# A change to a kernel

A Trainium2 kernel in Tile for eight cores. Each change is traced through the code before it is run; then its result is given, and at the end why.

## The reference

~~~python
import numpy as np
import jax
import jax.numpy as jnp
def _softmax(x, axis=-1):
    return jax.nn.softmax(x, axis=axis)
def _gelu(x):
    return jax.nn.gelu(x, approximate=True)
def _silu(x):
    return jax.nn.silu(x)
def _sigmoid(x):
    return jax.nn.sigmoid(x)
def _layernorm(x, axis=-1, eps=1e-05):
    m = jnp.mean(x, axis=axis, keepdims=True)
    v = jnp.var(x, axis=axis, keepdims=True)
    return (x - m) / jnp.sqrt(v + eps)
def _scatter_add(tgt, idx, src, axis=0):
    return tgt.at[idx].add(src)
def _segment_sum(src, seg, n):
    return jax.ops.segment_sum(src, seg, n)
kernel_name = 'mk_adj_preln_d1_adj_r2_cf4238'
def setup_float32(seed: int=0):
    np.random.seed(seed)
    _w = jnp.asarray
    def _rec_inputs():
        import jax
        import jax.numpy as jnp
        _gk = jax.random.key(0)
        x = -0.0002037 + 1 * jax.random.normal(jax.random.fold_in(_gk, 1), (5000, 128), jnp.float32)
        _a = jax.random.bernoulli(jax.random.fold_in(_gk, 2), 0.0004, (5000, 5000))
        _a = jnp.logical_or(_a, jnp.swapaxes(_a, -1, -2))
        _a = jnp.logical_or(_a, jnp.eye(5000, dtype=bool))
        _af = _a.astype(jnp.float32)
        adj = _af
        return (x, adj)
    x, adj = _rec_inputs()
    def _L0_gnn_setup():
        import jax, jax.numpy as jnp
        import numpy as np
        N = 5000
        F = 128
        C = 16
        AL = 0.1
        EPS = 1e-12
        key = jax.random.key(0)
        k1, k2, k3, k4 = jax.random.split(key, 4)
        A = (jax.random.uniform(k1, (N, N)) > 0.99).astype(jnp.float32)
        x = jax.random.normal(k2, (N, F), dtype=jnp.float32)
        h0 = jax.random.normal(k3, (N, F), dtype=jnp.float32)
        labels = jax.random.randint(k4, (N,), 0, C)
        y = jax.nn.one_hot(labels, C, dtype=jnp.float32)
        return {'input': x, 'A': A, 'h0': h0, 'y': y}
    _L0_gnn_all = _L0_gnn_setup()
    _L0_gnn_in = {k: v for k, v in _L0_gnn_all.items() if k in ('h0', 'y')}
    del _L0_gnn_all
    return {'x': x, 'adj': adj, 'L0_gnn_h0': _L0_gnn_in['h0'], 'L0_gnn_y': _L0_gnn_in['y']}
def reference_float32(x, adj, L0_gnn_h0, L0_gnn_y):
    import jax
    import jax.numpy as jnp
    def _L0_gnn_ref(input, A, h0, y):
        import jax, jax.numpy as jnp
        import numpy as np
        N = 5000
        F = 128
        C = 16
        AL = 0.1
        EPS = 1e-12
        adj = A * (y @ y.T)
        row_l1 = jnp.maximum(jnp.sum(jnp.abs(adj), axis=1, keepdims=True), EPS)
        adj = adj / row_l1
        support = adj @ input
        return (1.0 - AL) * support + AL * h0
    h = jnp.maximum(_layernorm(x, axis=-1), 0.0)
    x = x + _L0_gnn_ref(h, adj, L0_gnn_h0, L0_gnn_y)
    return x
_drawn_inputs = setup_float32
def setup_float32(seed=0):
    import zlib
    import numpy as np
    out = dict(_drawn_inputs(seed))
    spreads = {}
    factors = {}
    for name, (base, spread) in spreads.items():
        noise = np.random.default_rng([zlib.crc32(name.encode()), seed]).standard_normal(out[name].shape)
        drawn = base * np.exp(spread * noise) if base else spread * noise
        out[name] = jnp.asarray(drawn.astype(out[name].dtype))
    for name, factor in factors.items():
        out[name] = (out[name] * factor).astype(out[name].dtype)
    return out
def setup_inputs():
    return {k: jnp.asarray(v).astype(jnp.bfloat16) for k, v in setup_float32(0).items()}
def reference(**inputs):
    out = reference_float32(**{k: v.astype(jnp.float32) for k, v in inputs.items()})
    return jax.tree.map(lambda v: v.astype(jnp.bfloat16), out)
~~~

## The kernel

This version passes the check below.

~~~python
import concourse.bass as bass
import concourse.tile as tile
from concourse import mybir
from concourse.masks import make_identity
from concourse.replica_groups import (
    get_dma_mask_from_physical,
    logical_to_physical_core_id,
)
from concourse.libnrt import PhysicalAddress
BF = mybir.dt.bfloat16
F32 = mybir.dt.float32
U16 = mybir.dt.uint16
ALU = mybir.AluOpType
ACTF = mybir.ActivationFunctionType
ENG = mybir.EngineType
NC = 8
R = 625
B = 125
NB = 5
T = 40
F = 128
N = 5000
AL = 0.1
EPS_L1 = 1e-12
EPS_LN = 1e-5
SHARD = ("core_a", "core_b", "hbm")
GROUPS = ([0, 1], [2, 3], [4])
STEPS = (
    [(0, 0, 8), (0, 8, 8), (1, 0, 8), (1, 8, 8)]
    + [(0, 16, 8), (0, 24, 8), (0, 32, 8)]
    + [(1, 16, 8), (1, 24, 8), (1, 32, 8)]
    + [(2, 0, 16), (2, 16, 16), (2, 32, 8)]
)
CHUNKS = ((0, 4, 0, 256), (4, 4, 0, 256), (0, 3, 250, 375), (3, 3, 250, 375), (6, 2, 250, 375))
FOLD = (0, 1, 2, 3, 4, 5, 7, 8)
HA = 2
def input_shard_spec():
    return {
        "x": (SHARD, None),
        "adj": (SHARD, None),
        "L0_gnn_h0": (SHARD, None),
    }
def tile_cols(t):
    if t < 16:
        k, o, step = t // 8, t % 8 // 2 * 256 + t % 2, 2
    else:
        r, q = divmod(t - 16, 3)
        k = 2 + r // 3
        o, step = (r % 3 * 375 + q, 2) if q < 2 else (r % 3 * 375 + 250, 1)
    return k, o, o + 127 * step + 1, step
def kernel(tc, ins, outs):
    nc = tc.nc
    x, adj, h0, y = ins["x"], ins["adj"], ins["L0_gnn_h0"], ins["L0_gnn_y"]
    out = outs[0]
    groups = [list(range(NC))]
    with (
        tc.tile_pool(name="sb", bufs=1) as sb,
        tc.tile_pool(name="gs", bufs=3) as gs,
        tc.tile_pool(name="vs", bufs=9) as vs,
        tc.tile_pool(name="wk", bufs=3) as wk,
        tc.tile_pool(name="psa", bufs=1, space=bass.MemoryType.PSUM) as psa,
        tc.tile_pool(name="psg", bufs=5, space=bass.MemoryType.PSUM) as psg,
        tc.tile_pool(name="pso", bufs=1, space=bass.MemoryType.PSUM) as pso,
        tc.manual_schedule(
            engines={ENG.PE, ENG.DVE, ENG.Activation, ENG.SP, ENG.Pool}
        ),
    ):
        def rows(d, g):
            return d[g * 250 : min(R, (g + 1) * 250)].rearrange("(p b) c -> p b c", p=B)
        def rows01(d):
            return d[0:500].rearrange("(v p e) c -> p v (e c)", v=2, e=2)
        steps = STEPS
        last = len(steps) - 1
        xs = sb.tile([B, NB, F], BF, name="xs")
        nc.sync.dma_start(
            out=xs[:, 0:4].rearrange("p (v e) f -> p v (e f)", v=2), in_=rows01(x)
        )
        nc.scalar.dma_start(out=xs[:, 4:5], in_=rows(x, 2))
        pid = nc.sync.partition_id()
        yn = sb.tile([B, T, 16], BF, name="yn")
        yr = y[:, :].rearrange("(r i) c -> r i c", r=NC)
        nc.scalar.dma_start(
            out=yn[:, 0:16].rearrange("p (r e) c -> p r (e c)", e=2),
            in_=yr[:, 0:250].rearrange("r (p e) c -> p r (e c)", e=2),
        )
        yo = sb.tile([B, NB, 16], BF, name="yo")
        ym = y[bass.ds(pid * R, R), :]
        nc.sync.dma_start(out=yo[:, 0:2], in_=rows(ym, 0))
        y3 = yn[:, 16:T].rearrange("p (r q) c -> p r (q c)", q=3)
        A = [
            [
                [sb.tile([B, n * w + 8], BF, name=f"A{b}_{k}") for k, (_, n, _, w) in enumerate(CHUNKS)]
                for b in bl
            ]
            for bl in GROUPS
        ]
        for ag in A:
            for ab in ag:
                for a, (_, n, _, w) in zip(ab, CHUNKS):
                    nc.gpsimd.memset(a[:, n * w :], 0.0)
        def load_a(g, k):
            r0, n, c0, w = CHUNKS[k]
            for bi, ab in enumerate(A[g]):
                nc.sync.dma_start(
                    out=ab[k][:, 0 : n * w].rearrange("p (r i) -> p r i", i=w),
                    in_=rows(adj, g)[:, bi, :].rearrange("p (r i) -> p r i", i=R)[
                        :, r0 : r0 + n, c0 : c0 + w
                    ],
                )
        load_a(0, 0)
        for g in (1, 2):
            nc.sync.dma_start(out=yo[:, 2 * g : min(NB, 2 * g + 2)], in_=rows(ym, g))
        load_a(0, 1)
        nc.sync.dma_start(
            out=y3[:, :, 0:32],
            in_=yr[:, 250:500].rearrange("r (p e) c -> p r (e c)", e=2),
        )
        ident = sb.tile([128, 128], BF, name="ident")
        make_identity(nc, ident[:])
        epsb = sb.tile([B, 1], F32, name="epsb")
        nc.vector.memset(epsb[:], EPS_LN)
        zero = sb.tile([128, 512], BF, name="zero")
        nc.vector.memset(zero[:], 0.0)
        yz = sb.tile([128, 2, NB, 128], BF, name="yz")
        nc.vector.memset(yz[:], 0.0)
        yop = sb.tile([B, NB, 2, 32], BF, name="yop")
        nc.vector.memset(yop[:], 0.0)
        ones = sb.tile([B, 32], BF, name="ones")
        nc.vector.memset(ones[:], 1.0)
        sel = sb.tile([128, 1], BF, name="sel")
        nc.vector.memset(sel[:], 1.0 / 32.0)
        P = psa.tile([128, 2, 1024], BF, name="P")
        nc.vector.memset(P[:, 1].bitcast(F32), 0.0)
        sd = sb.tile([B, NB], F32, name="sd")
        nc.scalar.activation(sd[:, 0:1], epsb[:], ACTF.Sqrt)
        early = pso.tile([128, 1024], BF, name="acc")
        def warm(k, out=P[:, 0]):
            for _ in range(k):
                nc.tensor.matmul(
                    out.bitcast(F32),
                    lhsT=zero[:, 0:128],
                    rhs=zero[:],
                    start=True,
                    stop=True,
                )
        yT = sb.tile([128, 5, B], BF, name="yT")
        yf = yn[:].rearrange("p t c -> p (t c)")
        def make_yt(m0, m1, pt, copy):
            for m in range(m0, m1):
                nc.tensor.transpose(
                    pt[:, (m - m0) * 128 : (m - m0) * 128 + B],
                    yf[:, 128 * m : 128 * m + 128],
                    ident[:B, :B],
                )
            copy(
                yT[:, m0:m1],
                pt[:, 0 : (m1 - m0) * 128].rearrange("p (u w) -> p u w", w=128)[
                    :, :, 0:B
                ],
            )
        def pad_yo(b0, b1):
            for e in range(2):
                nc.gpsimd.tensor_copy(
                    yop[:, b0:b1, e, 16 * e : 16 * e + 16], yo[:, b0:b1]
                )
        def make_yz(b0, b1, copy, pt):
            for e in range(2):
                for b in range(b0, b1):
                    for k in range(4):
                        s = e * (b1 - b0) + b - b0
                        nc.tensor.matmul(
                            pt[32 * k : 32 * k + 32, s * 128 : s * 128 + B],
                            lhsT=yop[:, b, e, :],
                            rhs=ident[:B, :B],
                            is_transpose=True,
                            start=True,
                            stop=True,
                            tile_position=(0, 32 * k),
                        )
            return lambda: copy(
                yz[:, :, b0:b1, 0:B],
                pt[:, 0 : 2 * (b1 - b0) * 128].rearrange(
                    "p (e b w) -> p e b w", e=2, w=128
                )[:, :, :, 0:B],
            )
        own = [sb.tile([B, len(bl), F], BF, name=f"own{g}") for g, bl in enumerate(GROUPS)]
        recv = [
            sb.tile([B, NC, len(bl), F], BF, name=f"recv{g}")
            for g, bl in enumerate(GROUPS[:2])
        ]
        recv.append(nc.dram_tensor("recv2", [NC, B, F], BF))
        xh = sb.tile([B, NB, F], F32, name="xh")
        M = [
            sb.tile([B, T, len(bl), 128], BF, name=f"M{g}") for g, bl in enumerate(GROUPS)
        ]
        acc = [pso.tile([128, 512], F32, name="acc")] * 2
        ac0 = (0, 256, 0)
        Gs = {}
        Vs = {}
        def stage_g(c, dve=(), amid=None):
            g, t0, nt = steps[c]
            bl = GROUPS[g]
            n = len(bl)
            w = n * 128
            G = gs.tile([B, nt, w], BF, name="G")
            Gs[c] = G
            gp = [psg.tile([B, 512], F32, name="g") for _ in range(4)]
            for mm in range(nt // 8):
                for e in range(2):
                    for k in range(4):
                        i = 2 * mm + e
                        nc.tensor.matmul(
                            gp[k][:, i * w : (i + 1) * w],
                            lhsT=yT[32 * k : 32 * k + 32, t0 // 8 + mm, :],
                            rhs=yz[32 * k : 32 * k + 32, e, bl[0] : bl[0] + n, :],
                            start=True,
                            stop=True,
                            tile_position=(32 * k, 0),
                        )
            gv = G[:].rearrange("p (m k e) w -> p k m (e w)", k=4, e=2)
            for k in range(4):
                if amid and k == 2:
                    amid()
                cp = nc.vector.tensor_copy if k in dve else nc.scalar.copy
                cp(
                    gv[:, k],
                    gp[k][:, 0 : nt // 4 * w].rearrange("p (m ew) -> p m ew", ew=2 * w),
                )
        def stage_t(c, later=False, parts=1, between=None):
            g, t0, nt = steps[c]
            n = len(GROUPS[g])
            for bi in range(n):
                for tt in range(nt):
                    t = t0 + tt
                    k, ca, cb, cs = tile_cols(t)
                    sl = (tt * n + bi) * 64
                    for h in range(2):
                        p0, p1 = (0, 64) if h == 0 else (64, B)
                        nc.tensor.matmul(
                            P[:, h, sl : sl + p1 - p0],
                            lhsT=A[g][bi][k][p0:p1, ca:cb:cs],
                            rhs=ident[p0:p1, p0:p1],
                            is_transpose=True,
                            start=True,
                            stop=True,
                            tile_position=(64 * h, 0),
                        )
            for u in range(parts):
                ta, tb = nt * u // parts, nt * (u + 1) // parts
                if u:
                    between()
                nc.vector.tensor_tensor(
                    M[g][:, t0 + ta : t0 + tb].rearrange("p t b (h w) -> p (t b) h w", h=2),
                    P[:B, :, ta * n * 64 : tb * n * 64].rearrange("p h (s w) -> p s h w", w=64),
                    Gs[c][:, ta:tb].rearrange("p t (b h w) -> p (t b) h w", h=2, w=64),
                    ALU.mult,
                )
            if not later:
                stage_abs(c)
        def stage_abs(c):
            g, t0, nt = steps[c]
            ns = nt * len(GROUPS[g])
            m = M[g][:, t0 : t0 + nt]
            V = vs.tile([B, ns * 128], BF, name="V")
            Vs[c] = V
            nc.vector.tensor_scalar(
                V[:].bitcast(U16),
                m.rearrange("p t b w -> p (t b w)").bitcast(U16),
                0x7FFF,
                None,
                ALU.bitwise_and,
            )
            if folded(c):
                for u in range(4):
                    nc.gpsimd.tensor_tensor(
                        V[:, u * 256 : u * 256 + 256],
                        V[:, u * 256 : u * 256 + 256],
                        V[:, 1024 + u * 256 : 1280 + u * 256],
                        ALU.add,
                    )
        def folded(c):
            return c in FOLD
        def stage_ones(cs):
            n = len(GROUPS[steps[cs[0]][0]])
            w = n * 128
            aS = psg.tile([128, 512], F32, name="g")
            for c in cs:
                nt = steps[c][2] // 2 if folded(c) else steps[c][2]
                for t in range(nt):
                    nc.tensor.matmul(
                        aS[32 * (t % 4) : 32 * (t % 4) + 32, 0:w],
                        lhsT=ones[:],
                        rhs=Vs[c][:, t * w : (t + 1) * w],
                        start=c == cs[0] and t < 4,
                        stop=c == cs[-1] and t >= nt - 4,
                        tile_position=(0, 32 * (t % 4)),
                    )
            S = wk.tile([128, 2, 256], BF, name="S")
            nc.scalar.copy(S[:, 0, 0:w], aS[:, 0:w])
            nc.vector.tensor_tensor(S[:, 1, 0:w], aS[:, 0:w], S[:, 0, 0:w], ALU.subtract)
            return S
        def h_tile(t):
            if t < 16:
                return hall[0][:, t // 2, t % 2 * F : (t % 2 + 1) * F]
            r, q = divmod(t - 16, 3)
            return hall[1][:, r, q * F : (q + 1) * F]
        def stage_main(c):
            g, t0, nt = steps[c]
            n = len(GROUPS[g])
            if g == 2 and t0 == 0:
                acc.append(psg.tile([128, 512], F32, name="g"))
            for t in range(t0, t0 + nt):
                for bi in range(n):
                    a0 = ac0[g] + bi * F
                    nc.tensor.matmul(
                        acc[g][:, a0 : a0 + F],
                        lhsT=M[g][:, t, bi, :],
                        rhs=h_tile(t),
                        start=t == (16 if g == 1 else 0) and bi == 0,
                        stop=t == T - 1 and bi == n - 1,
                    )
        def sums(l1, S):
            for bi in range(2):
                for u in range(2):
                    nc.tensor.matmul(
                        l1[:, bi : bi + 1],
                        lhsT=S[:, u, bi * 128 : bi * 128 + 128],
                        rhs=sel[:],
                        start=u == 0,
                        stop=u == 1,
                    )
        def direct(l1, c):
            _, t0, nt = steps[c]
            for t in range(nt):
                nc.tensor.matmul(
                    l1[:, 0:1],
                    lhsT=Vs[c][:, t * 128 : t * 128 + 128],
                    rhs=ones[:, 0:1],
                    start=t0 + t == 0,
                    stop=t0 + t == T - 1,
                )
        def scales(g, l1, between=None):
            n = len(GROUPS[g])
            r = wk.tile([B, 2], F32, name="r")
            nc.vector.tensor_scalar(
                r[:, 0:n], l1[:B, 0:n], EPS_L1, 1.0 / (1.0 - AL), ALU.max, ALU.mult
            )
            if between:
                between()
            r2 = wk.tile([B, 2], F32, name="r2")
            nc.vector.reciprocal(r2[:, 0:n], r[:, 0:n])
            return r2
        def finish(g, sup, r2, engines):
            for bi, (b, eng) in enumerate(zip(GROUPS[g], engines)):
                src = sup[:B, ac0[g] + bi * F : ac0[g] + bi * F + F]
                if eng is nc.gpsimd:
                    t = wk.tile([B, F], F32, name="t")
                    nc.scalar.activation(t[:], src, ACTF.Copy, scale=r2[:, bi : bi + 1])
                    eng.tensor_tensor(own[g][:, bi, :], t[:], xh[:, b, :], ALU.add)
                    continue
                eng.scalar_tensor_tensor(
                    own[g][:, bi, :],
                    src,
                    r2[:, bi : bi + 1],
                    xh[:, b, :],
                    ALU.mult,
                    ALU.add,
                )
        def store(g):
            o = out[:, :].rearrange("(r i) f -> r i f", r=NC)[
                :, g * 250 : min(R, g * 250 + 250), :
            ]
            op = o.rearrange("r (p b) f -> p r b f", p=B)
            nc.sync.dma_start(out=op[:, 0], in_=own[g][:])
            if g < 2:
                nc.sync.dma_start(out=op[:, 1:NC], in_=recv[g][:, 1:NC])
            else:
                nc.sync.dma_start(
                    out=o[1:NC].rearrange("r i f -> r (i f)").rearrange("r (k w) -> r k w", k=16),
                    in_=recv[g][1:NC].rearrange("r i f -> r (i f)").rearrange("r (k w) -> r k w", k=16),
                )
        def gather():
            shared = [t[:] for t in recv]
            with tc.collective(
                replica_groups=groups, shared_outs=shared, sems=len(recv)
            ) as cc:
                for arm in tc.SwitchCoreId([ENG.Pool, ENG.SP], n=128):
                    rank = arm.logical % NC
                    root = arm.logical - rank
                    dst = PhysicalAddress.from_phys(logical_to_physical_core_id(root))
                    mask_from = lambda lg: get_dma_mask_from_physical(
                        logical_to_physical_core_id(lg), logical_to_physical_core_id(root)
                    )
                    if rank == 0:
                        cc.wait_entry_barrier(synchronizes=shared)
                        total = sum(
                            bin(mask_from(root + i)).count("1") for i in range(1, NC)
                        )
                        for g, sem in enumerate(cc.sems):
                            cc.wait_inc(sem, total, acquire=[recv[g][:]])
                            store(g)
                    else:
                        for g, sem in enumerate(cc.sems):
                            cc.remote_dma(
                                recv[g][:, rank] if g < 2 else recv[g][rank],
                                own[g][:] if g < 2 else own[g][:, 0],
                                remote_sem=sem,
                                pid=dst.pnc,
                                routing_id=arm.pa.rid,
                                dma_engine_mask=mask_from(arm.logical),
                            )
        hall = [
            sb.tile([B, NC, HA * F], BF, name="hall0"),
            sb.tile([B, NC, (NB - HA) * F], BF, name="hall1"),
        ]
        with tc.collective(
            replica_groups=groups, shared_outs=[h[:] for h in hall], sems=2
        ) as cc:
            st = sb.tile([B, NB, nc.vector.BN_STATS_DIM], F32, name="st")
            mv = sb.tile([B, NB, nc.vector.BN_AGGR_DIM], F32, name="mv")
            for q in range(NB):
                nc.vector.bn_stats(st[:, q, :], xs[:, q, :])
            for q in range(NB):
                nc.vector.bn_aggr(mv[:, q, :], st[:, q, :])
            rstd = sb.tile([B, NB], F32, name="rstd")
            nmr = sb.tile([B, NB], F32, name="nmr")
            nc.scalar.activation(sd[:], mv[:, :, 1], ACTF.Sqrt, bias=epsb[:])
            nc.vector.reciprocal(rstd[:], sd[:])
            nc.vector.scalar_tensor_tensor(
                nmr[:], mv[:, :, 0], -1.0, rstd[:], ALU.mult, ALU.mult
            )
            hl = [
                sb.tile([B, HA * F], BF, name="hl0"),
                sb.tile([B, (NB - HA) * F], BF, name="hl1"),
            ]
            lt = sb.tile([B, 3, F], F32, name="lt")
            def hl_of(q):
                return hl[0][:, q * F : (q + 1) * F] if q < HA else hl[1][:, (q - HA) * F : (q - HA + 1) * F]
            def ln_act(q):
                nc.scalar.activation(
                    hl_of(q),
                    xs[:, q, :],
                    ACTF.Relu,
                    bias=nmr[:, q : q + 1],
                    scale=rstd[:, q : q + 1],
                )
            def ln0(eng, q, i):
                eng.tensor_scalar(
                    lt[:, i], xs[:, q, :], mv[:, q, 0:1], mv[:, q, 0:1], ALU.max, ALU.subtract
                )
            def ln1(eng, q, i):
                eng.tensor_scalar(hl_of(q), lt[:, i], rstd[:, q : q + 1], None, ALU.mult)
            warm(7, early[:])
            make_yt(0, 2, psg.tile([128, 1024], BF, name="g"), nc.scalar.copy)
            pad_yo(0, 2)
            make_yz(0, 2, nc.vector.tensor_copy, early)()
            ln_act(0)
            ln_act(1)
            ln0(nc.vector, 2, 0)
            stage_g(0, dve=(1,))
            stage_t(0, later=True, parts=2, between=lambda: ln1(nc.vector, 2, 0))
            def exchange(i):
                inc = cc.remote_dma_broadcast_einops(
                    hall[i][:], hl[i][:], remote_sem=cc.sems[i], repeat="R p f -> S p R f"
                )
                cc.wait_inc(cc.sems[i], inc, acquire=[hall[i][:]])
            exchange(0)
            pad_yo(2, 5)
            ln0(nc.gpsimd, 3, 1)
            ln1(nc.gpsimd, 3, 1)
            ln0(nc.gpsimd, 4, 2)
            stage_g(1)
            make_yz(2, 5, nc.vector.tensor_copy, early)()
            stage_abs(0)
            stage_t(1)
            ln1(nc.gpsimd, 4, 2)
            exchange(1)
        seen = sb.tile([1, 2, 8], BF, name="seen")
        nc.sync.dma_start(out=seen[:, 0], in_=hl[0][0:1, HA * F - 8 :])
        load_a(1, 0)
        nc.sync.dma_start(
            out=y3[:, :, 32:48], in_=yr[:, 500:R].rearrange("r p c -> p r c")
        )
        load_a(1, 1)
        load_a(0, 2)
        load_a(0, 3)
        nc.sync.dma_start(out=seen[:, 1], in_=hl[1][0:1, (NB - HA) * F - 8 :])
        load_a(0, 4)
        hs = sb.tile([B, NB, F], BF, name="hs")
        nc.sync.dma_start(
            out=hs[:, 0:4].rearrange("p (v e) f -> p v (e f)", v=2), in_=rows01(h0)
        )
        nc.sync.dma_start(out=hs[:, 4:5], in_=rows(h0, 2))
        for k in (2, 3, 4):
            load_a(1, k)
        for k in range(5):
            load_a(2, k)
        stage_g(2)
        stage_main(0)
        def later_yt(m0, m1):
            make_yt(m0, m1, psg.tile([128, 1024], BF, name="g"), nc.scalar.copy)
        def l1_tile():
            return psg.tile([128, 512], F32, name="g")
        for c in range(2, last + 1):
            if c == last:
                l1 = l1_tile()
                direct(l1, 10)
                stage_t(c)
                nc.vector.scalar_tensor_tensor(
                    xh[:, 4], hs[:, 4], AL, xs[:, 4], ALU.mult, ALU.add
                )
            if c == 2:
                stage_g(c + 1, amid=lambda: later_yt(2, 3))
            elif c == 3:
                stage_g(c + 1, amid=lambda: later_yt(3, 5))
            elif c < last:
                stage_g(c + 1)
            if c == 9:
                l1 = l1_tile()
                sums(l1, S)
                r2 = scales(0, l1)
            if c == 11:
                l1 = l1_tile()
                sums(l1, S)
                r2 = scales(
                    1,
                    l1,
                    lambda: nc.vector.tensor_tensor(
                        sup[:, 256:], sup[:, 256:], acc[1][:, 256:], ALU.add
                    ),
                )
                finish(1, sup, r2, (nc.vector, nc.gpsimd))
            if c < last:
                stage_t(c, later=c == 10)
            if c == 8:
                S = stage_ones([0, 1, 4, 5, 6])
            if c == 10:
                S = stage_ones([2, 3, 7, 8, 9])
                stage_abs(c)
            if c in (7, 8):
                b = slice(2 * c - 14, 2 * c - 12)
                nc.vector.scalar_tensor_tensor(
                    xh[:, b], hs[:, b], AL, xs[:, b], ALU.mult, ALU.add
                )
            if c == 9:
                finish(0, sup, r2, (nc.vector, nc.gpsimd))
            stage_main(c - 1)
            if c == 7:
                sup = sb.tile([128, 512], F32, name="sup")
                nc.scalar.copy(sup[:], acc[0][:])
        direct(l1, last - 1)
        direct(l1, last)
        r2 = scales(2, l1)
        stage_main(last)
        finish(2, acc[2], r2, (nc.vector,))
        gather()
~~~

## The check

Each version is built for the chip and then run in the instruction-level simulator with its race detector on. The run must end, and the outputs must be finite and agree with the reference within bounds. A version can fail by a data race, a semaphore race, a deadlock, NaN or inf, wrong values, a read of memory that it has not written, or a refusal by the build. The simulator fills memory that was never written with NaN and refuses most reads of bytes that still belong to an earlier tile. Tile gives a tile its slot at its first write; tiles of one tag take their slots in the order in which the code first writes them, while other ready work may be reordered; a deadlock over slots is found when the kernel is built.

## Change 1, to the kernel above

~~~diff
--- before.py
+++ after.py
@@ -379,36 +379,33 @@
                     out=o[1:NC].rearrange("r i f -> r (i f)").rearrange("r (k w) -> r k w", k=16),
                     in_=recv[g][1:NC].rearrange("r i f -> r (i f)").rearrange("r (k w) -> r k w", k=16),
                 )
-        def gather():
-            shared = [t[:] for t in recv]
-            with tc.collective(
-                replica_groups=groups, shared_outs=shared, sems=len(recv)
-            ) as cc:
-                for arm in tc.SwitchCoreId([ENG.Pool, ENG.SP], n=128):
-                    rank = arm.logical % NC
-                    root = arm.logical - rank
-                    dst = PhysicalAddress.from_phys(logical_to_physical_core_id(root))
-                    mask_from = lambda lg: get_dma_mask_from_physical(
-                        logical_to_physical_core_id(lg), logical_to_physical_core_id(root)
+        def gather(cc, units):
+            for arm in tc.SwitchCoreId([ENG.Pool, ENG.SP], n=128):
+                rank = arm.logical % NC
+                root = arm.logical - rank
+                dst = PhysicalAddress.from_phys(logical_to_physical_core_id(root))
+                mask_from = lambda lg: get_dma_mask_from_physical(
+                    logical_to_physical_core_id(lg), logical_to_physical_core_id(root)
+                )
+                if rank == 0:
+                    if 0 in units:
+                        cc.wait_entry_barrier(synchronizes=[t[:] for t in recv])
+                    total = sum(
+                        bin(mask_from(root + i)).count("1") for i in range(1, NC)
                     )
-                    if rank == 0:
-                        cc.wait_entry_barrier(synchronizes=shared)
-                        total = sum(
-                            bin(mask_from(root + i)).count("1") for i in range(1, NC)
+                    for g in units:
+                        cc.wait_inc(cc.sems[g], total, acquire=[recv[g][:]])
+                        store(g)
+                else:
+                    for g in units:
+                        cc.remote_dma(
+                            recv[g][:, rank] if g < 2 else recv[g][rank],
+                            own[g][:] if g < 2 else own[g][:, 0],
+                            remote_sem=cc.sems[g],
+                            pid=dst.pnc,
+                            routing_id=arm.pa.rid,
+                            dma_engine_mask=mask_from(arm.logical),
                         )
-                        for g, sem in enumerate(cc.sems):
-                            cc.wait_inc(sem, total, acquire=[recv[g][:]])
-                            store(g)
-                    else:
-                        for g, sem in enumerate(cc.sems):
-                            cc.remote_dma(
-                                recv[g][:, rank] if g < 2 else recv[g][rank],
-                                own[g][:] if g < 2 else own[g][:, 0],
-                                remote_sem=sem,
-                                pid=dst.pnc,
-                                routing_id=arm.pa.rid,
-                                dma_engine_mask=mask_from(arm.logical),
-                            )
         hall = [
             sb.tile([B, NC, HA * F], BF, name="hall0"),
             sb.tile([B, NC, (NB - HA) * F], BF, name="hall1"),
@@ -501,7 +498,9 @@
             make_yt(m0, m1, psg.tile([128, 1024], BF, name="g"), nc.scalar.copy)
         def l1_tile():
             return psg.tile([128, 512], F32, name="g")
-        for c in range(2, last + 1):
+        S = r2 = sup = l1 = None
+        def step(c):
+            nonlocal S, r2, sup, l1
             if c == last:
                 l1 = l1_tile()
                 direct(l1, 10)
@@ -519,17 +518,10 @@
                 l1 = l1_tile()
                 sums(l1, S)
                 r2 = scales(0, l1)
-            if c == 11:
                 l1 = l1_tile()
                 sums(l1, S)
-                r2 = scales(
-                    1,
-                    l1,
-                    lambda: nc.vector.tensor_tensor(
-                        sup[:, 256:], sup[:, 256:], acc[1][:, 256:], ALU.add
-                    ),
-                )
-                finish(1, sup, r2, (nc.vector, nc.gpsimd))
+                r2 = scales(1, l1)
+                finish(1, sup, r2, (nc.gpsimd, nc.gpsimd))
             if c < last:
                 stage_t(c, later=c == 10)
             if c == 8:
@@ -545,12 +537,24 @@
             if c == 9:
                 finish(0, sup, r2, (nc.vector, nc.gpsimd))
             stage_main(c - 1)
+            if c == 10:
+                nc.vector.tensor_tensor(
+                    sup[:, 256:], sup[:, 256:], acc[1][:, 256:], ALU.add
+                )
             if c == 7:
                 sup = sb.tile([128, 512], F32, name="sup")
                 nc.scalar.copy(sup[:], acc[0][:])
-        direct(l1, last - 1)
-        direct(l1, last)
-        r2 = scales(2, l1)
-        stage_main(last)
-        finish(2, acc[2], r2, (nc.vector,))
-        gather()
+        for c in range(2, 11):
+            step(c)
+        with tc.collective(
+            replica_groups=groups, shared_outs=[t[:] for t in recv], sems=len(recv)
+        ) as cc:
+            gather(cc, (0,))
+            for c in range(11, last + 1):
+                step(c)
+            direct(l1, last - 1)
+            direct(l1, last)
+            r2 = scales(2, l1)
+            stage_main(last)
+            finish(2, acc[2], r2, (nc.vector,))
+            gather(cc, (1, 2))
~~~

### Trace

1. The diff, hunk by hunk.
 - `gather(cc, units)`: the collective's opening leaves the function. The barrier is under `if 0 in units`, and the loops run over `units`. It touches `recv`, `own`, `cc.sems[g]` and the Pool and SP queues.
 - `for c in range(2, last + 1)` becomes `step(c)`, with `nonlocal S, r2, sup, l1`.
 - The line `if c == 11:` goes. Its `l1_tile`, `sums`, `scales(1, ...)` and `finish(1, ...)` now stand under the text above them. Both `finish(1)` engines are `nc.gpsimd`, and the lambda goes. Touched: tags "g", "r", "r2", "t", and `sup`, `own[1]`.
 - A new `if c == 10:` after `stage_main(c - 1)` adds `acc[1][:, 256:]` into `sup[:, 256:]` on VectorE.
 - The tail runs steps 2 to 10, opens the collective, calls `gather(cc, (0,))`, runs steps 11 and 12 and the ending, then calls `gather(cc, (1, 2))`.

2. Names. `S = r2 = sup = l1 = None` stands before `def step`. `S` is set at c=8, `sup` at c=7, `l1` and `r2` at c=9 and again at c=12. After the loop `direct(l1, last - 1)` takes the `l1` that step(12) made. No name is read as None: step 9 reads `S` (from 8) and `sup` (from 7).

3. Which block holds the moved lines? The hunk's first context lines are `l1 = l1_tile()`, `sums(l1, S)`, `r2 = scales(0, l1)`, the body of `if c == 9:`. With `if c == 11:` gone and the indentation kept, `l1 = l1_tile()`, `sums(l1, S)`, `r2 = scales(1, l1)`, `finish(1, sup, r2, ...)` all run at c=9. The hunk's counts, 17 old lines and 10 new, agree with this reading.

4. What does `S` hold at c=9? It was last assigned at c=8: `S = stage_ones([0, 1, 4, 5, 6])`. Those five steps in `STEPS` are (0,0,8), (0,8,8), (0,16,8), (0,24,8), (0,32,8), all of group 0. The second `sums(l1, S)` thus forms group 0's row sums again, and `scales(1, l1)` gives group 0's reciprocals. Group 1's own sums come from `S = stage_ones([2, 3, 7, 8, 9])` at c=10, which is later. After c=10 no line calls `sums`, so that `S` is never used.

5. Does the overwritten `r2` hurt group 0? `finish(0, sup, r2, ...)` runs at the end of step 9 with the second `r2`. It came from the same `S` with the same constants, so its values equal the first ones. Group 0 is unharmed.

6. What does `sup[:, 256:]` hold when `finish(1)` reads it at c=9? `ac0 = (0, 256, 0)`, so group 1 uses columns 256 to 511.
 - Step 7 runs `stage_main(6)` and then `nc.scalar.copy(sup[:], acc[0][:])`. By then `stage_main(2)` and `stage_main(3)` have accumulated group 1 for t = 0 to 15.
 - Tiles t = 16 to 39 of group 1 are steps 7, 8 and 9, accumulated by `stage_main(7)` at c=8, `stage_main(8)` at c=9 and `stage_main(9)` at c=10. They begin anew with `start=t == 16`.
 - The addition into `sup[:, 256:]` is at the end of c=10.
 `finish(1)` at c=9 comes before it in code order. Tile orders the later VectorE write behind the ScalarE read of the same tile, so `own[1]` deterministically gets only t = 0 to 15.

7. How large is the miss? By `h_tile`, t < 16 reads `hall[0]`, which is `hl[0]`: blocks q = 0, 1, that is rows 0 to 249 of each core. Group 1's rows are 250 to 499 of a core, blocks 2 and 3. Their diagonal entry, which `adj` always has through `eye`, sits in a column of `hall[1]`, so in t ≥ 16. Off the diagonal a row has about 5000 × 0.0008 = 4 entries, and about one sixteenth of them share its label. So the row sum is near 1.25 and most of the support is the diagonal. Without it, about 0.9 × relu(layernorm(x)) is missing, of order 0.5 per element, in 250 of every 625 rows. The wrong `r2` adds to that. `own[1]` stays finite, since group 0's sums are at least about 1 through its own diagonals.

8. Could something else stop the run first? Slots of tag "g": `bufs=5`. At c=9 `stage_g(10)` takes four, then two l1 tiles follow. Each G bank is freed by its copy on ScalarE or VectorE, each l1 by its `tensor_scalar` in `scales`. PE, for the second `sums`, needs the oldest of five slots freed by a ScalarE copy already issued ahead of `finish(1)`. There is no cycle. At c=11 `acc.append` takes one and keeps it, and at c=12 `l1` takes one more; no `stage_g` follows.

9. ScalarE at c=9: `finish(1)` does two ACTIVATEs from SBUF `sup` with `scale=r2`, waiting on VectorE's `reciprocal`, which waits on PE's sums. VectorE's earlier work does not depend on those ACTIVATEs. Pool then adds `t` and `xh[:, b, :]`, both in SBUF; the Trainium skill's PSUM page bars GpSimd from PSUM, and neither operand lies there. `xh` blocks 2 and 3 are written at c=8, since `slice(2 * c - 14, ...)` gives 2:4. Tag "t" gets three tiles on `bufs=3`.

10. The new addition at c=10 has one PSUM input, `acc[1][:, 256:]`, and one SBUF input, which the Trainium skill's PSUM page allows. It waits for `stage_main(9)` on PE by the tile's dependencies. The write to `sup` has no later reader.

11. The split gather. The root's SP waits `cc.sems[0]` to `total`, stores group 0, then later waits `sems[1]` and `sems[2]`. No other load sits on SP after step 10. Other ranks' Pool sends need `own[0]`, finished at c=9, and no rank needs the root's store for steps 11 and 12. Each semaphore has its own group, so counts do not mix. What the builder does with a second `SwitchCoreId` in one collective is not printed.

12. Weighing: the earliest certain fault is `finish(1)` at c=9, with group 0's row sums and without tiles 16 to 39 of group 1. It occurs on every schedule, ordered and finite, so neither a race nor NaN is expected from it. A refusal or hang from the split collective is possible but no printed line points to it. The forecast is wrong values in rows 250 to 499 of every core's part of the output.

Verdict before the run: it gives wrong values (chance of passing: 2 in 100).

### Result

The version gave wrong values.

~~~text
AssertionError: relative error 2.587347e-01 > 2e-2
assert 0.2587346658234356 < 0.02
~~~

## Trying a fix

Steps 3, 4 and 6 of the trace found this fault. The error of 0.2587 against 0.02 comes from `finish(1, ...)` at c=9, set off by the removed line `if c == 11:`. Restoring it puts group 1's sums and ending after the c=10 addition; early group 0 sends stay.

~~~diff
--- before.py
+++ after.py
@@ -519,4 +519,5 @@
                 sums(l1, S)
                 r2 = scales(0, l1)
+            if c == 11:
                 l1 = l1_tile()
                 sums(l1, S)
~~~

At c=11 `S` holds the sums of steps 2, 3, 7, 8 and 9, and `sup[:, 256:]` holds all 40 tiles. Tag "g" is used in the original order. The new risk is that Pool and ScalarE now finish both blocks of group 1 inside the collective, between its two switches. The failing run already built and ended with that split, and the new waits form no cycle, so a pass is likely. Chance of passing: 88 in 100.

The patched version passed the check.

The run confirms that the restored condition cures the fault: the split gather, both `nc.gpsimd` engines and the separate c=10 addition stay. Only the move of group 1's sums and ending to c=9, which was the fault, is taken back. It does not test those parts one by one, and the patched version was not run on a chip. The one added line issues no new instruction; it puts group 1's sums and ending after the work of c=10 that they need.

## Why change 1 failed

The rule is from the code: a group's sums and support must both be complete before `finish` reads them, since ordering a read against a later write does not give it the later value. Before the change `if c == 11:` kept group 1 behind its `stage_ones` at c=10, and the lambda in `scales` added `acc[1]` before `finish`. A chip would compute the same wrong arithmetic, since the program order itself is wrong (not run).

The trace in hindsight. The forecast before change 1's run was right. Steps 3, 4 and 6 decided it, and they hold.

Step 2 is false in "`l1` and `r2` at c=9 and again at c=12": only `l1` is set at c=12; `r2` is next set after the loop by `r2 = scales(2, l1)`.

Step 11's "The root's SP waits `cc.sems[0]` to `total`" holds only for the second store of the group. `wait_inc` itself executes nothing by default, and the first store, from `own[0]`, does not wait for the count. The second, also issued on SP, reads `recv[0]`, named in `acquire=`, and so waits for it.

Step 11 left the second `SwitchCoreId` open. The patched version keeps the split gather and both `nc.gpsimd` in `finish(1)`, so under this check neither is a fault.

To carry over. When an `if` line is deleted and its body falls under the preceding condition, check which iteration last assigned each reused name (`S`, `sup`) and whether the accumulations it reads are finished by then. When an addition or its reader is moved, the addition must still precede every read that needs its sum.
